# A change to a kernel

A Trainium2 kernel in raw Bass. Each change is traced through the code before it is run; then its result is given, and at the end why.

## The inputs

From the reference program:

~~~python
kernel_name = 'mk_gps_d1_gnn_r8_9af66a'
~~~

The reference program's inputs, by name, type and shape:

~~~text
x: float32 [12500, 256]
src: int32 [200000]
dst: int32 [200000]
edge_weight: float32 [200000]
L0_gnn_W_l: float32 [256, 256]
L0_gnn_b_l: float32 [256]
L0_gnn_W_r: float32 [256, 256]
L0_mix_Wq: float32 [256, 256]
L0_mix_Wk: float32 [256, 256]
L0_mix_Wv: float32 [256, 256]
L0_mix_Wm: float32 [256, 256]
L0_mix_W1: float32 [512, 512]
L0_mix_W2: float32 [512, 256]
L0_mix_g1: float32 [256]
L0_mix_b1: float32 [256]
L0_mix_g2: float32 [256]
L0_mix_b2: float32 [256]
L0_ffn_attention_mask: float32 [8, 1, 1, 512]
L0_ffn_wr: float32 [256, 1]
L0_ffn_br: float32 [1]
L0_ffn_w1: float32 [256, 1024]
L0_ffn_b1: float32 [1024]
L0_ffn_w2: float32 [1024, 256]
L0_ffn_b2: float32 [256]
~~~

## The kernel

This version passes the check below. Parts that the changes do not touch are left out, as marked.

~~~python
import numpy as np
import concourse.bass as bass
from concourse import mybir
from contextlib import ExitStack
f32 = mybir.dt.float32
f16 = mybir.dt.float16
f32r = mybir.dt.float32r
i32 = mybir.dt.int32
ALU = mybir.AluOpType
ACT = mybir.ActivationFunctionType
AX = mybir.AxisListType
P = 128
N, D, E = 12500, 256, 200000
NBLK = -(-N // P)
NPAD = NBLK * P
LASTROWS = N - (NBLK - 1) * P
NSUP = NBLK // 2
SB = 2 * P
TPG = 4
GE = TPG * P
KG, MG = 2, 6
NG = NSUP * (KG + MG)
RING = 6
# ... lines 24 to 26 left out
CH = -(-NG // P)
LASTC = FULLG - (CH - 1) * P
PADNODE = NPAD - 1
HEADS = 8
DH = D // HEADS
HPC = P // DH
LN_EPS, ATT_EPS = 1e-5, 1e-6
HF = 4 * D
KK = max(1, N // 2) - 1
# ... lines 36 to 47 stand in the diff
LNS, LNT = 4, 3
OHN = 4
GPAD = (NG * GE - E) // P
NBATCH = NBLK // BPB
LASTCUT = ((0, 4), (4, BPB))
GROW = 2 * D + 4
GRING, GBANKS, LRING = 4, 4, 3
GCH = 7
NFIRST = 30
GCOEF = 4
AGW = D + 1
assert NBLK % 2 == 0 and NSEL % 2 == 1 and NBLK % BPB == 0 and NBLK % PCH == 0 and NG * GE >= E and NG <= CH * P
assert NSUP % GCH == 0 and 0 < LASTC < P and KG * 3 == RING and MG == RING and MFULL % 2 == 0
def past(i, k):
    return not isinstance(i, int) or i >= k
# ... lines 63 to 77 left out
def alone(eng, stood):
    eng.sem_inc(stood, 1)
# ... lines 80 to 84 left out
    def link(self, ins):
        self.n += 1
        ins.then_inc(self.sem, 1)
        self.eng.wait_ge(self.sem, self.base + self.n)
def build(nc, x, src, dst, W_l, b_l, W_r, Wq, Wk, Wv, Wm, W1, W2, g1, b1, g2, b2, wr, br, w1, fb1, w2, fb2, out):
    ds = bass.ds
    ctx = ExitStack()
    with ctx:
        def sb(name, shape, dt=f32):
            return ctx.enter_context(nc.sbuf_tensor(name, shape, dt))
        def sem(name):
            return ctx.enter_context(nc.semaphore(name))
        xtab = nc.dram_tensor("xtab", (NPAD, 2 * D), f16, kind="Internal").ap()
        bounds_d = nc.dram_tensor("bounds_d", (CH * P, 2), i32, kind="Internal").ap()
# ... lines 99 to 107 left out
        def flat(v):
            return v.rearrange("p a b -> p (a b)")
# ... lines 110 to 117 left out
        gath_raw = sb("gath_raw", [P, RING * TPG * GROW // 2])
# ... lines 119 to 134 left out
        wtok = sb("wtok", [P, NBLK])
# ... lines 136 to 148 left out
        iotaf = sb("iotaf", [P, P])
        blkbase = sb("blkbase", [P, NBLK + 1])
        pcol = sb("pcol", [P, 1])
# ... lines 152 to 164 left out
        work = sb("work", [P, 7184])
# ... lines 166 to 168 left out
        def part(base, a, shape):
            n = int(np.prod(shape))
            v = base[:, a:a + n]
            if len(shape) == 2:
                v = v.rearrange("p (a b) -> p a b", a=shape[0])
            if len(shape) == 3:
                v = v.rearrange("p (a b c) -> p a b c", a=shape[0], b=shape[1])
            return v
        ps = ctx.enter_context(nc.psum_tensor("ps", [P, 8, 512], f32))
        BA, BB, BC, BD, BE, BF, BG = range(7)
# ... lines 179 to 181 left out
        def bank(b, shape=(2, 256)):
            return part(ps[:, b, :], 0, shape)
        cst = sem("cst")
        stood = sem("stood")
        wts_in = sem("wts_in")
        wlr_in = sem("wlr_in")
        ffw_in = sem("ffw_in")
# ... lines 189 to 216 left out
        grp_used = sem("grp_used")
# ... lines 218 to 280 left out
        base_out = sem("base_out")
        coef_set = sem("coef_set")
        coef_out = sem("coef_out")
        s_cnt = sem("s_cnt")
        s_tot = sem("s_tot")
        s_tab_set = sem("s_tab_set")
        s_in_col = sem("s_in_col")
        s_lane = sem("s_lane")
        s_a = sem("s_a")
        s_mm = sem("s_mm")
        s_idx = sem("s_idx")
        fstage = [sem(f"fstage{i}") for i in range(FSLOTS)]
        f_in = [sem(f"f_in{i}") for i in range(FSLOTS)]
        f_T_ps = sem("f_T_ps")
        f_wh = sem("f_wh")
        f_wl = sem("f_wl")
# ... lines 297 to 309 left out
        ln_t = [gath_raw[:, s * BPB * D:(s + 1) * BPB * D].bitcast(f16).rearrange("p (b c) -> p b c", c=2 * D)
# ... lines 311 to 315 left out
        kx = [part(work, 512 * s, (2, D)) for s in range(3)]
        kxn = part(work, 1536, (2, D))
        kxT = [part(work, 2048 + 512 * s, (2, SB)) for s in range(3)]
        kmin = part(work, 3584, (2, D))
        kk_s = part(work, 4096, (2, D))
        vaug = part(work, 4608, (2, 2, P + 1))
        qmin = part(work, 5136, (2, SB))
        qout = [part(work, 5648 + 512 * s, (2, SB)) for s in range(3)]
        mx = [part(work, 512 * s, (2, D)) for s in range(2)]
        mxT = [part(work, 1024 + 512 * s, (2, SB)) for s in range(2)]
        mq = [part(work, 2048 + 512 * s, (2, SB)) for s in range(2)]
        mmsgT = part(work, 3072, (2, SB))
        mynT = part(work, 3584, (2, SB))
        mmsg = myn = part(work, 4096, (2, D))
        mh1 = part(work, 4608, (4, SB))
        mr = [part(work, 5632 + 512 * s, (2, D)) for s in range(2)]
        gr = [part(work, 512 * s, (2, D)) for s in range(4)]
        glin = [part(lin_raw, 2 * D + 4 * D * s, (2, 2 * D)) for s in range(LRING)]
        gma = [part(work, 2048 + 512 * s, (2, D)) for s in range(2)]
        gaT = [part(work, 3072 + 512 * s, (2, SB)) for s in range(2)]
        gx = [agg[:, 2 * i:2 * i + 2, 0:D] for i in range(NSUP)]
        ident_r = lin_raw[:, 0:P]
        gkeep = gath_raw[:, 512 * GRING:512 * GRING + 2560]
        gmv = part(gkeep, 0, (NBLK, 2))
        gf, gb, gg, gdot, gve, grc = (gkeep[:, 256 + 128 * k:256 + 128 * k + NBLK] for k in range(6))
        gcoef = part(gkeep, 1024, (NBLK, GCOEF))
        gsum = gkeep[:, 1500:1501]
        gjunk = part(gkeep, 1536, (2, D))
        lin_h = [part(flat(wkv_s[:, :, :]), 512 * s, (2, D)).bitcast(f32r) for s in range(2)]
        lin_l = [wq_s[:, :, :], part(work, 6656, (2, D))]
        raw_i = work[0:1, 3584:3584 + 2 * NG].bitcast(i32)
        raw_f = work[0:1, 5648:5648 + 2 * NG].rearrange("o (g k) -> o g k", k=2)
        raw_c, raw_n = (work[0:1, a:a + NG - 1] for a in (6480, 5136))
# ... lines 349 to 371 stand in the diff
        frow = [part(pool2, 2048 + 1024 * k, (2, 2 * D)) for k in range(FSLOTS)]
        f_xh = [part(pool2r, 5120 + 512 * k, (2, SB)) for k in range(FSLOTS)]
        f_xl = [part(pool2r, 14848 + 512 * k, (2, SB)) for k in range(FSLOTS)]
        fo = [part(pool2, 6656 + 512 * k, (2, D)) for k in range(FSLOTS)]
        fh = part(pool2, 8192, (HF // P, SB))
        f_junk = part(pool2, 10240, (2, D))
        fw1_s = part(pool2, 10752, (2, HF))
        fw2_s = part(pool2, 10752 + 2 * HF, (HF // P, D))
        fh_h = part(pool2r, 16384, (HF // P, SB))
        fw1_h = part(pool2r, 20480, (2, HF))
        fw2_h = part(pool2r, 20480 + 2 * HF, (HF // P, D))
        fh_l = part(pool2r, 8192, (HF // P, SB))
        fw1_l = part(pool2r, 10752, (2, HF))
        fw2_l = part(pool2r, 10752 + 2 * HF, (HF // P, D))
        def seg_values(eng, etype, g0, n):
            table = bnd[0:1, :, :].rearrange("o g k -> o (g k)")
            ap = table[0:1, 3 * g0:3 * g0 + 3 * n] if isinstance(g0, int) else table[0:1, ds(g0 * 3, 3 * n)]
# ... lines 389 to 394 left out
        def m_first(i):
            return KG * NSUP + MG * i - (max(0, i - MFULL) if isinstance(i, int) else 0)
        def m_groups(i):
            return MG - 1 if isinstance(i, int) and i >= MFULL else MG
        def place(g):
            return g % RING, g // RING
        def m_place(i, t):
            if isinstance(i, int):
# ... lines 403 to 405 left out
        tail = list(range(NG - TAIL, NG))
# ... lines 407 to 409 left out
        later_loads = [(wm_s[:, :, :], Wm.rearrange("(k p) n -> p k n", p=P)),
                       (w1_s[:, :, :], W1.rearrange("(k p) n -> p k n", p=P)),
                       (w2_s[:, :, :], W2.rearrange("(k p) n -> p k n", p=P)),
                       (bl_s[:, :], b_l.unsqueeze(0).to_broadcast([P, D])),
                       (g2_s[:, :], g2.unsqueeze(0).to_broadcast([P, D])),
                       (b2_s[:, :], b2.unsqueeze(0).to_broadcast([P, D])),
                       (fb2_s[:, :], fb2.unsqueeze(0).to_broadcast([P, D])),
                       (wr_s[:, :], wr.rearrange("d o -> o d").to_broadcast([P, D])),
                       (br_s[:, :], br.unsqueeze(0).to_broadcast([P, 1])),
# ... lines 419 to 421 left out
        def bcast(v, n, w=D):
            return v.unsqueeze(1).to_broadcast([P, n, w])
        block = ctx.enter_context(nc.Block())
        @block.sync
        def _(e):
# ... lines 427 to 465 left out
            e.dma_start(raw_i, bounds_d[0:NG, :].rearrange("(o g) k -> o (g k)", o=1)).then_inc(bnd_in, 16)
# ... lines 467 to 469 left out
            def k_io(i, s, j):
# ... lines 471 to 475 left out
                e.dma_start(turned(xt_d, i), flat(kxT[s])).then_inc(xt_out[s], 16)
                e.wait_ge(k_Q, i + 1)
                e.dma_start(turned(q_d, i), flat(qout[s])).then_inc(q_out[s], 16)
# ... lines 479 to 483 left out
            def m_load(i, s):
                e.dma_start(mx[s], rows(x, 2 * i)).then_inc(m_x_in[s], 16)
                e.dma_start(flat(mq[s]), turned(q_d, i)).then_inc(m_q_in[s], 16)
            def m_load_xT(i, s):
                e.dma_start(flat(mxT[s]), turned(xt_d, i)).then_inc(m_xT_in[s], 16)
            m_load(0, 0)
            m_load_xT(0, 0)
            def l_store(i, s):
                e.wait_ge(l_lo, i + 1)
                to = turned(lin_d, i)
                e.dma_start(to[:, 0:2 * D], flat(lin_h[s].bitcast(f32))).then_inc(l_out[s], 16)
                e.dma_start(to[:, 2 * D:4 * D], flat(lin_l[s])).then_inc(l_out[s], 16)
            def m_io(i, s, j):
# ... lines 497 to 501 left out
                if past(i, 2):
                    e.wait_ge(m_r, i - 1)
                    e.dma_start(turned(r_d, i - 2), flat(mr[s])).then_inc(r_out[s], 16)
# ... lines 505 to 512 left out
            e.dma_start(turned(r_d, NSUP - 2), flat(mr[(NSUP - 2) % 2])).then_inc(r_out[(NSUP - 2) % 2], 16)
            def g_load(i):
                s = i % GRING
                e.dma_start(flat(gr[s]), turned(r_d, i)).then_inc(g_in[s], 16)
# ... lines 517 to 525 left out
            e.dma_start(turned(r_d, NSUP - 1), flat(mr[(NSUP - 1) % 2])).then_inc(r_out[(NSUP - 1) % 2], 16)
            def g_store(p):
                e.wait_ge(g_base, p + 1)
                e.dma_start(rows(out, 2 * p), gx[p]).then_inc(base_first if p < NFIRST else base_out, 16)
# ... lines 530 to 538 left out
            e.wait_ge(base_first, 16 * NFIRST)
            e.wait_ge(g_ma, NSUP)
            e.wait_ge(g_T_ps, NSUP)
            e.dma_start(fw1_s, w1.rearrange("(k p) n -> p k n", p=P)).then_inc(ffw_in, 16)
            e.dma_start(fw2_s, w2.rearrange("(k p) n -> p k n", p=P)).then_inc(ffw_in, 16)
            e.wait_ge(coef_set, 1)
            e.dma_start(coef_d.rearrange("(p b) k -> p (b k)", p=P), flat(gcoef)).then_inc(coef_out, 16)
# ... lines 546 to 548 left out
        def _(e):
# ... lines 550 to 559 left out
            e.affine_select(out=hm, in_=ones[:, :].rearrange("p (h d) -> p h d", d=DH), compare_op=ALU.is_ge, fill=0.0,
                            base=0, pattern=[[-DH, P // DH], [0, DH]], channel_multiplier=1).then_inc(cst, 1)
            e.wait_ge(cst, 5)
            e.affine_select(out=hm, in_=hm, compare_op=ALU.is_ge, fill=0.0,
                            base=DH - 1, pattern=[[DH, P // DH], [0, DH]], channel_multiplier=-1).then_inc(cst, 1)
            e.affine_select(out=lastvalid[:, :], in_=ones[:, 0:1], compare_op=ALU.is_gt, fill=0.0,
                            base=LASTROWS, pattern=[[0, 1]], channel_multiplier=-1).then_inc(cst, 1)
            e.iota(iotaf[:, :], pattern=[[1, P]], base=0, channel_multiplier=0,
# ... lines 568 to 570 left out
            e.iota(pcol[:, :], pattern=[[0, 1]], base=0, channel_multiplier=1,
# ... lines 572 to 582 left out
            for g in range(NG):
                s = g % RING
                if g >= RING:
                    e.wait_ge(grp_used, g - RING + 1)
                    alone(e, stood)
                for t in range(TPG):
                    if g * TPG + t >= NG * TPG - GPAD:
                        continue
                    e.indirect_dma_start(
                        out=gath[:, TPG * s + t, 0:2 * D], out_offset=None, in_=xtab[:, :],
                        in_offset=bass.IndirectOffsetOnAxis(ap=srcI[:, g, t:t + 1], axis=0)
# ... lines 594 to 598 left out
            for i in range(NSUP):
                if i >= LRING:
                    e.wait_ge(g_ps, i - LRING + 1)
                    alone(e, stood)
                e.dma_start(flat(glin[i % LRING]), turned(lin_d, i)).then_inc(lin_in[i % LRING], 16)
            e.wait_ge(s_idx, 1)
            e.wait_ge(base_first, 16 * NFIRST)
            e.wait_ge(base_out, 16 * (NSUP - NFIRST))
            e.wait_ge(coef_out, 16)
            def f_gather(i, s, n):
                c = sel_idx[:, ds(2 * i, n), :] if not isinstance(i, int) else sel_idx[:, 2 * i:2 * i + n, :]
                e.tensor_copy(fstg[s][:, 0:n, :], c).then_inc(fstage[s], 1)
            def f_io(i, s, j):
                end = isinstance(i, int) and i == FSTEPS - 1
                n, r = (1, LASTSEL) if end else (2, P)
                if past(i, FSLOTS):
                    e.wait_ge(f_out[s], 32 * j)
                    alone(e, stood)
                f_gather(i, s, n)
                e.wait_ge(fstage[s], j + 1)
                alone(e, stood)
                for u in range(n):
                    e.indirect_dma_start(out=frow[s][0:r, u, D:2 * D], out_offset=None, in_=out[:, :],
                                         in_offset=bass.IndirectOffsetOnAxis(ap=fstg[s][0:r, u, 0:1], axis=0)
                                         ).then_inc(f_in[s], 16)
                    e.indirect_dma_start(out=fco[s][0:r, u, :], out_offset=None, in_=coef_d[:, :],
                                         in_offset=bass.IndirectOffsetOnAxis(ap=fstg[s][0:r, u, 1:2], axis=0)
                                         ).then_inc(f_in[s], 16)
                if past(i, 2):
                    scatter(i - 2, (s + 1) % FSLOTS, 2, P)
            def scatter(i, s, n, r):
                e.wait_ge(f_o, i + 1)
                alone(e, stood)
                for u in range(n):
                    e.indirect_dma_start(out=out[:, :], in_=fo[s][0:r, u, :], in_offset=None,
                                         out_offset=bass.IndirectOffsetOnAxis(ap=fstg[s][0:r, u, 0:1], axis=0)
                                         ).then_inc(f_out[s], 16)
# ... lines 636 to 639 left out
        def _(e):
# ... lines 641 to 650 left out
            def ln_stats(m):
# ... lines 652 to 656 left out
                alone(e, stood)
# ... lines 658 to 662 left out
                v.reciprocal(ln_rc, ln_ve).then_inc(ln_var, 1)
            def ln_shift(m):
                e.wait_ge(ln_rstd, m + 1)
                c = slice(m * BPB, (m + 1) * BPB)
                v.scalar_tensor_tensor(out=nmr[:, c], in0=mv[:, :, 0], scalar=-1.0, in1=rstd[:, c],
                                       op0=ALU.mult, op1=ALU.mult).then_inc(ln_tab, 1)
            def ln_low(m):
                e.wait_ge(ln_hi, m + 1)
                t = ln_t[m % LNT]
                v.tensor_tensor(t[:, :, D:2 * D], ln_x[m], t[:, :, 0:D], ALU.subtract).then_inc(ln_lo, 1)
            def ln_low_last(m):
                t = ln_t[m % LNT]
                for h, (a, z) in enumerate(LASTCUT):
                    e.wait_ge(ln_hi, m + 1 + h)
                    v.tensor_tensor(t[:, a:z, D:2 * D], ln_x[m][:, a:z, :], t[:, a:z, 0:D], ALU.subtract).then_inc(ln_lo, 1)
            def dst_chunk(c):
                n = min(P, NG - c * P)
# ... lines 680 to 691 left out
            v.tensor_reduce(lo_hi[:, :, 0], edges_f[:, 1, :, :], AX.X, ALU.min).then_inc(bnd_found, 1)
            v.tensor_reduce(lo_hi[:, :, 1], edges_f[:, 1, :, :], AX.X, ALU.max).then_inc(bnd_found, 1)
# ... lines 694 to 704 left out
            v.tensor_scalar(res_s[:, :], rstd[:, :], 2.0, 1.0, ALU.mult, ALU.add).then_inc(res_set, 1)
            v.tensor_scalar(res_b[:, :], nmr[:, :], 2.0, None, ALU.mult).then_inc(res_set, 1)
# ... lines 707 to 712 left out
            for k in range(2):
                v.memset(ps[:, BG + k, 0:AGW], 0.0).then_inc(seg_added, 1)
            v.tensor_copy(ps[:, BF, 0:P], iotaf[:, :]).then_inc(iota_ps, 1)
# ... lines 716 to 733 left out
            def one_hot(g, b, p, columns):
                e.wait_ge(seg_done, p + 1)
                c = dsts[:, g * TPG:(g + 1) * TPG] if isinstance(g, int) else dsts[:, ds(g * TPG, TPG)]
                shape = [P, TPG, P]
                v.scalar_tensor_tensor(out=onehots[:, ds(p % OHN * TPG, TPG), :],
                                       in0=ps[:, columns:columns + 1, 0:P].to_broadcast(shape),
                                       scalar=blkbase[:, ds(b, 1)], in1=c.unsqueeze(2).to_broadcast(shape),
                                       op0=ALU.add, op1=ALU.is_equal).then_inc(oh_ready, 1)
            def add_before():
# ... lines 743 to 747 left out
                v.tensor_scalar(own_sum, nought[:, :].unsqueeze(1).to_broadcast([P, 1, AGW]), 1.0, None, ALU.mult).then_inc(seg_added, 1)
# ... lines 749 to 785 left out
            v.tensor_copy(ps[:, BA, 0:P], iotaf[:, :]).then_inc(iota_ps, 1)
# ... lines 787 to 798 left out
            def norm_stats(src, k, var_sem, base):
# ... lines 800 to 809 left out
                v.reciprocal(ln_c2[k], ln_v2[k]).then_inc(var_sem, 1)
# ... lines 811 to 819 left out
            def l_even(i, s, j):
# ... lines 821 to 823 left out
                v.tensor_tensor(lin_l[s], bank(BD), bcast(bl_s[:, :], 2), ALU.add).then_inc(l_ev, 1)
            def l_low(i, s):
                e.wait_ge(l_hi, i + 1)
                v.tensor_tensor(lin_l[s].bitcast(f32r), lin_l[s], lin_h[s].bitcast(f32), ALU.subtract).then_inc(l_lo, 1)
            def m_body(i, s, j):
# ... lines 829 to 840 left out
                for c in range(2):
                    a = c * (2 * P + HPC)
                    last = v.tensor_scalar(mden[:, :].rearrange("p (u c h) -> p u c h", u=2, c=2)[:, :, c, :],
                                           ps[:, BB:BC + 1, a:a + HPC], ATT_EPS, 1.0 / N, ALU.add, ALU.mult)
                own.link(last)
                own.link(v.reciprocal(mden[:, :], mden[:, :]))
                heads = (lambda t: t.rearrange("p u (h d) -> p u h d", d=DH))
                v.tensor_tensor(heads(mmsg), heads(ps[:, BB:BC + 1, HPC:HPC + D]),
                                mden[:, :].rearrange("p (u h) -> p u h", u=2).unsqueeze(3).to_broadcast([P, 2, HEADS, DH]),
                                ALU.mult).then_inc(m_msg, 1)
                seg(g0 + 1, BA, *spans[1])
# ... lines 852 to 855 left out
                for t in range(2, 4):
                    seg(g0 + t, BA, *spans[t])
                e.wait_ge(m_y_ps, i + 1)
                norm_stats(bank(BC), 0, m_v1, ch)
                seg(g0 + 4, BA, *spans[4])
                if past(i, 1):
                    l_even(i - 1, 1 - s, j - 1 + s)
                for t in range(5, m_groups(i)):
                    seg(g0 + t, BA, *spans[t])
# ... lines 865 to 868 left out
            for t, g in enumerate(tail):
                seg(g, BA, *seg_values(e, mybir.EngineType.DVE, g, 1)[0])
# ... lines 871 to 881 left out
            e.wait_ge(grp_used, NG)
# ... lines 883 to 885 left out
            add_before()
            k = e.snap(full)
            e.wait_ge(seg_added, k + 2)
            base = own_m + 10 * NSUP
            own.at(base)
# ... lines 891 to 904 stand in the diff
                e.wait_ge(g_in[i % GRING], 16 * (i // GRING) + 16)
                e.wait_ge(g_ps, i + 1)
                v.scalar_tensor_tensor(out=x, in0=bank(GP[i % GBANKS]), scalar=0.0, in1=gr[i % GRING],
                                       op0=ALU.max, op1=ALU.add).then_inc(g_s, 1)
                e.wait_ge(g_s, i + 1)
# ... lines 910 to 912 left out
                for u in range(2):
                    last = v.bn_aggr(gmv[:, 2 * i + u, :], ln_st[i % 2][:, u, :])
                own.link(last)
            def g_scale(q):
                b = slice(2 * GCH * q, 2 * GCH * q + 2 * GCH)
                own.link(v.tensor_scalar(gve[:, b], gmv[:, b, 1], LN_EPS, None, ALU.add))
                v.reciprocal(grc[:, b], gve[:, b]).then_inc(g_v, 1)
            def g_affine(q):
                b = slice(2 * GCH * q, 2 * GCH * q + 2 * GCH)
                e.wait_ge(g_f, q + 1)
                v.scalar_tensor_tensor(out=gb[:, b], in0=gmv[:, b, 0], scalar=-1.0, in1=gf[:, b], op0=ALU.mult, op1=ALU.mult)
                v.tensor_scalar(gg[:, b], gf[:, b], 1.0, None, ALU.add).then_inc(g_c, 1)
            def g_dot(i):
                for u in range(2):
                    last = v.tensor_tensor_reduce(out=gjunk[:, u, :], in0=gx[i][:, u, :], in1=wr_s[:, :], scale=1.0,
                                                  scalar=0.0, op0=ALU.mult, op1=ALU.add,
                                                  accum_out=gdot[:, 2 * i + u:2 * i + u + 1])
# ... lines 930 to 939 left out
            own.link(v.tensor_scalar(gsum, gsum, -1.0, None, ALU.mult))
            own.link(v.scalar_tensor_tensor(out=gdot, in0=gmv[:, :, 0], scalar=gsum, in1=gdot, op0=ALU.mult, op1=ALU.add))
            own.link(v.tensor_tensor(gdot, gdot, gf, ALU.mult))
            own.link(v.tensor_scalar(wtok[:, :], gdot, br_s[:, 0:1], None, ALU.add))
            lastw = wtok[:, NBLK - 1:NBLK]
            own.link(v.tensor_scalar(small[:, 0:1], lastvalid[:, :], 1.0, 3.4e38, ALU.subtract, ALU.mult))
# ... lines 946 to 997 stand in the diff
                e.wait_ge(s_tot, n + 1)
            ranked(NDIG + 1)
            own.link(v.tensor_scalar(s_left, ps[:, BA, 0:1], -1.0, float(KK), ALU.mult, ALU.add))
            own.link(v.scalar_tensor_tensor(out=s_ties, in0=ps[:, BC, 0:NBLK], scalar=s_left, in1=s_eq,
                                            op0=ALU.is_lt, op1=ALU.mult))
            v.tensor_tensor(s_sel, s_ties, s_gt, ALU.add).then_inc(s_cnt, 1)
            ranked(NDIG + 3)
            own.link(v.scalar_tensor_tensor(out=s_rk, in0=s_sel, scalar=-8192.0, in1=ps[:, BC, 0:NBLK],
                                            op0=ALU.mult, op1=ALU.add))
            v.tensor_scalar(s_rcol, s_rk, 7, None, ALU.arith_shift_right)
            own.link(v.tensor_scalar(s_rpos, s_rk, P - 1, None, ALU.bitwise_and))
            v.tensor_copy(s_col, s_rcol)
            own.link(v.tensor_copy(s_pos, s_rpos))
            for c in range(NPCH):
# ... lines 1012 to 1024 stand in the diff
            own.link(v.tensor_scalar(s_blk, ps[:, BD, NSEL:2 * NSEL], float(P), None, ALU.mult))
# ... lines 1026 to 1034 stand in the diff
                    e.wait_ge(f_h_ps, 4 * (i - FSLOTS + 1))
                v.tensor_tensor(f_xl[s], bank(BA), f_xh[s].bitcast(f32), ALU.subtract).then_inc(f_xT, 1)
            def f_norm(i, s, j):
                n = 1 if isinstance(i, int) and i == FSTEPS - 1 else 2
                e.wait_ge(f_in[s], 64 * j + 32 * n)
                for u in range(n):
                    last = v.tensor_scalar(frow[s][:, u, 0:D], frow[s][:, u, D:2 * D], fco[s][:, u, 0:1], fco[s][:, u, 1:2],
                                           ALU.subtract, ALU.mult)
# ... lines 1043 to 1048 stand in the diff
                    f_norm(i + 1, (s + 1) % FSLOTS, j + (s + 1) // FSLOTS)
                for h in range(4):
                    e.wait_ge(f_hh, 4 * i + h + 1)
                    c = slice(2 * h, 2 * h + 2)
                    v.tensor_tensor(fh_l[:, c, :], fh[:, c, :], fh_h[:, c, :].bitcast(f32), ALU.subtract).then_inc(f_h, 1)
                if not (isinstance(i, int) and i == FSTEPS - 1):
# ... lines 1055 to 1058 left out
                v.tensor_tensor(f_junk[:, 0:n, :], bank(BF)[:, 0:n, :], bcast(fb2_s[:, :], n), ALU.add).then_inc(f_yb, 1)
# ... lines 1060 to 1062 left out
                for u in range(n):
                    last = v.scalar_tensor_tensor(out=fo[s][:, u, :], in0=f_junk[:, u, :], scalar=fco[s][:, u, 2:3],
                                                  in1=frow[s][:, u, D:2 * D], op0=ALU.mult, op1=ALU.add)
# ... lines 1066 to 1068 left out
        def _(e):
            a = nc.scalar
            own = Chain(e, own_act)
            def src_chunk(c):
                n = min(P, NG - c * P)
                e.wait_ge(tr_ps, c + 1)
                a.activation(srcI[:, c * P:c * P + n, :],
                             bank(c % 8, (TPG, P)).rearrange("p t g -> p g t")[:, 0:n, :], ACT.Copy).then_inc(src_ev, 1)
# ... lines 1077 to 1079 left out
            def ln_norm(m, p, z):
                for k in range(p, z):
                    c = slice(m * BPB + k, m * BPB + k + 1)
                    last = a.activation(ln_x[m][:, k, :], ln_x[m][:, k, :], ACT.Identity, bias=nmr[:, c], scale=rstd[:, c])
                last.then_inc(ln_xn, 1)
            def ln_high(m, p, z, n):
                e.wait_ge(ln_xn, n)
                a.activation(ln_t[m % LNT][:, p:z, 0:D], ln_x[m][:, p:z, :], ACT.Copy).then_inc(ln_hi, 1)
# ... lines 1088 to 1116 left out
            a.activation(kxT[0], bank(BA), ACT.Copy).then_inc(k_xnT, 1)
            def k_body(i, s, j):
# ... lines 1119 to 1136 left out
                if more:
# ... lines 1138 to 1141 left out
                    a.activation(kxT[s1], bank(BA), ACT.Copy).then_inc(k_xnT, 1)
# ... lines 1143 to 1145 left out
            def m_relu(i):
                for h in range(2):
# ... lines 1148 to 1150 left out
                    a.activation(mh1[:, 2 * h:2 * h + 2, :], bank(BD + h), ACT.Relu).then_inc(m_h1, 1)
            def m_normed(to, of, k, base, done):
                own.at(base)
                own.link(a.activation(ln_f2[k], ln_c2[k], ACT.Sqrt))
                for u in range(2):
                    last = a.activation(ln_b2[k][:, u:u + 1], ln_ng[k][:, u:u + 1], ACT.Copy,
                                        scale=ln_f2[k][:, u:u + 1])
# ... lines 1158 to 1162 left out
            def l_high(i, s):
                e.wait_ge(l_ev, i + 1)
                a.activation(lin_h[s], lin_l[s], ACT.Copy).then_inc(l_hi, 1)
# ... lines 1166 to 1168 left out
            def m_body(i, s, j):
# ... lines 1170 to 1174 left out
                a.activation(mmsgT, bank(BB), ACT.Copy).then_inc(m_msgT, 1)
# ... lines 1176 to 1178 left out
                for c in range(2):
                    last = a.activation(mynT[:, c, :], bank(BB)[:, c, :], ACT.Identity,
                                        bias=b1_s[:, c:c + 1], scale=g1_s[:, c:c + 1])
# ... lines 1182 to 1185 left out
                for u in range(2):
                    k = 2 * i + u
                    c = slice(k, k + 1) if isinstance(k, int) else ds(k, 1)
                    last = a.activation(mr[s][:, u, :], mx[s][:, u, :], ACT.Identity, bias=res_b[:, c], scale=res_s[:, c])
# ... lines 1190 to 1195 left out
            a.activation(ident_r, ident[:, :], ACT.Copy).then_inc(g_id, 1)
            l_high(NSUP - 1, (NSUP - 1) % 2)
            m_norm2(NSUP - 1, 4 * NSUP - 2)
            def g_means(i, s):
                for u in range(2):
                    c = ds(2 * i + u, 1) if not isinstance(i, int) else slice(2 * i + u, 2 * i + u + 1)
                    last = a.activation(gma[s][:, u, :], agg[:, c, 0:D], ACT.Copy, scale=rcnt[:, c])
                last.then_inc(g_ma, 1)
            def g_turned(i, s):
# ... lines 1205 to 1207 left out
                a.activation(gaT[s], bank(G_T[s]), ACT.Copy).then_inc(g_aT, 1)
            def g_root(q):
                b = slice(2 * GCH * q, 2 * GCH * q + 2 * GCH)
                e.wait_ge(g_v, q + 1)
                a.activation(gf[:, b], grc[:, b], ACT.Sqrt).then_inc(g_f, 1)
            def g_out(p):
                e.wait_ge(g_c, p // GCH + 1)
                for u in range(2):
                    b = slice(2 * p + u, 2 * p + u + 1)
                    last = a.activation(gx[p][:, u, :], gx[p][:, u, :], ACT.Identity, bias=gb[:, b], scale=gg[:, b])
# ... lines 1218 to 1230 left out
                    g_means(i + 3, 1 - i % 2)
                if i % GCH == 1 and i > GCH:
                    g_root(i // GCH - 1)
                for p in base_rows(i, made):
                    g_out(p)
                    made += 1
            g_root(NSUP // GCH - 1)
            for p in range(made, NSUP):
                g_out(p)
            for c in range(NPCH):
# ... lines 1241 to 1247 stand in the diff
            a.activation(fw2_h, fw2_s, ACT.Copy).then_inc(f_wh, 1)
            def f_copy(i, s):
                e.wait_ge(f_T_ps, i + 1)
                if past(i, FSLOTS):
                    e.wait_ge(f_h_ps, 4 * (i - FSLOTS + 1))
                a.activation(f_xh[s], bank(BA), ACT.Copy).then_inc(f_xT_h, 1)
            f_copy(0, 0)
            def f_high(i, h):
                e.wait_ge(f_g, 4 * i + h + 1)
                a.activation(fh_h[:, 2 * h:2 * h + 2, :], fh[:, 2 * h:2 * h + 2, :], ACT.Copy).then_inc(f_hh, 1)
            def f_body(i, s, j):
# ... lines 1259 to 1267 left out
                if not (isinstance(i, int) and i == FSTEPS - 1):
# ... lines 1269 to 1271 left out
        def _(e):
# ... lines 1273 to 1299 left out
            def seg(slot, use, first, more, end):
                padded = max(0, (use * RING + slot + 1) * TPG - (NG * TPG - GPAD)) if isinstance(use, int) else 0
# ... lines 1302 to 1321 left out
                t.matmul(ps[0:1, ds(BG + k % 2, 1), USED_AT:USED_AT + 1], one, one, start=False, stop=True,
                         skip_group_check=True).then_inc(grp_used, 1)
# ... lines 1324 to 1329 left out
            transposes(BA, kxn).then_inc(k_xT_ps, 1)
# ... lines 1331 to 1339 left out
            def k_body(i, s, j):
# ... lines 1341 to 1355 left out
                if more:
                    e.wait_ge(k_xn, i + 2)
                    transposes(BA, kxn).then_inc(k_xT_ps, 1)
# ... lines 1359 to 1453 left out
            def g_linear(i):
# ... lines 1455 to 1458 left out
                for k in range(2):
                    t.matmul(flat(to), ident_r, glin[i % LRING][:, k, :], start=k == 0, stop=False, skip_group_check=True)
# ... lines 1461 to 1472 left out
                if i + 2 < NSUP:
                    g_turn(i + 2)
                g_linear(i + 1)
            e.wait_ge(s_tab_set, 1)
            for r in range(NDIG):
# ... lines 1478 to 1484 stand in the diff
                t.matmul(ps[0:NBLK, BB, 0:P], of, ones16, start=True, stop=True).then_inc(s_tot, 1)
                t.matmul(ps[:, BC, 0:NBLK], tri16, of, start=True, stop=False)
                e.wait_ge(s_cnt, n)
                t.matmul(ps[:, BC, 0:NBLK], s_held, tri16[0:NBLK, 0:NBLK], start=False, stop=True).then_inc(s_tot, 1)
            e.wait_ge(s_cnt, 2 * NDIG + 1)
            t.matmul(ps[:, BA, 0:1], ones[:, :], s_above, start=True, stop=True)
            rank_of(s_eq, 2 * NDIG + 2)
            e.wait_ge(s_cnt, 2 * NDIG + 3)
            rank_of(s_sel, 2 * NDIG + 4)
            for c in range(NPCH):
# ... lines 1495 to 1501 stand in the diff
            def f_T(i, s, j, n):
                e.wait_ge(f_ff, i + 1)
                if past(i, 1):
                    e.wait_ge(f_xT, i)
                for u in range(n):
                    for c in range(2):
                        last = t.transpose(bank(BA)[:, c, u * P:(u + 1) * P], frow[s][:, u, c * P:(c + 1) * P],
                                           ident[:, :])
                last.then_inc(f_T_ps, 1)
            f_T(0, 0, 0, 2)
            def split_products(to, left, right, start, stop):
# ... lines 1513 to 1519 stand in the diff
                e.wait_ge(f_xT, i + 1)
                for o_ in range(HF // P):
                    if past(i, 1) and o_ % 2 == 0:
                        e.wait_ge(f_g, 4 * i - 3 + o_ // 2)
                    for c in range(2):
                        cols = slice(o_ * P, (o_ + 1) * P)
                        last = split_products(bank(BB + o_ // 2)[:, o_ % 2, :],
                                              [w[:, c, cols] for w in (fw1_h, fw1_l)],
                                              [x_[s][:, c, :] for x_ in (f_xh, f_xl)], c == 0, c == 1)
                    if o_ % 2:
                        last.then_inc(f_h_ps, 1)
                if not end:
                    k = 1 if isinstance(i, int) and i == FSTEPS - 2 else 2
# ... lines 1533 to 1538 stand in the diff
                            e.wait_ge(f_h, 4 * i + c // 2 + 1)
                        last = split_products(bank(BF)[:, u, :], [h_[:, c, u * P:(u + 1) * P] for h_ in (fh_h, fh_l)],
                                              [w[:, c, :] for w in (fw2_h, fw2_l)], c == 0, c == HF // P - 1)
                last.then_inc(f_y_ps, 1)
            steps(e, f_body, FSTEPS, FSLOTS, 2)
_INS = {"x": "x", "src": "src", "dst": "dst", "W_l": "L0_gnn_W_l", "b_l": "L0_gnn_b_l", "W_r": "L0_gnn_W_r",
# ... lines 1545 to 1548 left out
def kernel(**inputs):
# ... lines 1550 to 1553 left out
    for name, key in _INS.items():
# ... lines 1555 to 1560 left out
        args[name] = nc.dram_tensor(f"{name}_in", a.shape, mybir.dt.from_np(a.dtype), kind="ExternalInput").ap()
# ... lines 1562 to 1565 left out
~~~

## The check

Each version is built for the chip and then run in the instruction-level simulator with its race detector on. The run must end, and the outputs must be finite and agree with the reference within bounds. A version can fail by a data race, a semaphore race, a deadlock, NaN or inf, wrong values, a read of memory that it has not written, or a refusal by the build. The simulator fills memory that was never written with NaN and refuses most reads of bytes that still belong to an earlier tile.

## Change 1, to the kernel above

~~~diff
--- before.py
+++ after.py
@@ -36,12 +36,11 @@
 NSEL = -(-KK // P)
 LASTSEL = KK - (NSEL - 1) * P
 DIGIT = 4
-HALFD = 16 // DIGIT
-NDIG = 2 * HALFD
+NDIG = 32 // DIGIT
 CAND = (1 << DIGIT) - 1
 PCH = 14
 NPCH = NBLK // PCH
-CHALF = (NPCH - NPCH // 2, NPCH // 2)
+CHALF = (NPCH // 2, NPCH - NPCH // 2)
 FSTEPS = -(-NSEL // 2)
 FSLOTS = 3
 BPB = 7
@@ -349,23 +348,28 @@
         pool2 = agg[:, :, :].rearrange("p b c -> p (b c)")
         pool2r = split_raw[:, :, :].rearrange("p b c -> p (b c)")
         topk = dstF[:, :, :].rearrange("p g t -> p (g t)")
-        s_tab = part(topk, 0, (HALFD, 16))[:, :, 0:CAND]
-        s_unit = part(topk, 64, (HALFD, 16))[:, :, 0:CAND]
-        s_cand, s_next, s_counts, s_got = (topk[:, a:a + CAND] for a in (128, 144, 160, 176))
-        s_found, s_prefix, s_left, s_above = (topk[:, a:a + 1] for a in (192, 193, 194, 195))
-        s_key, s_half = (topk[:, a:a + NBLK].bitcast(i32) for a in (300, 400))
-        s_hi, s_low, s_over, s_keys = (topk[:, a:a + NBLK] for a in (500, 600, 700, 800))
+        s_counts, s_got = (topk[:, a:a + CAND + 1] for a in (160, 176))
+        s_found, s_left, s_above = (topk[:, a:a + 1] for a in (192, 194, 195))
+        s_key, s_sign, s_nib = (topk[:, a:a + NBLK].bitcast(i32) for a in (300, 400, 500))
+        s_bits = topk[:, 800:800 + NBLK]
         s_rk, s_rcol, s_rpos = (topk[:, a:a + NBLK].bitcast(i32) for a in (900, 1000, 1100))
         s_blk, s_lan = (topk[:, a:a + NSEL] for a in (1200, 1264))
         topk16 = srcI[:, :, :].rearrange("p g t -> p (g t)").bitcast(f16)
-        iota16, tri16, ones16 = (topk16[:, a:a + P] for a in (0, 128, 256))
-        col16, blk16 = topk16[:, 384:384 + NSEL], topk16[:, 448:448 + NBLK]
+        tri16, ones16 = (topk16[:, a:a + P] for a in (128, 256))
+        blk16 = topk16[:, 448:448 + NBLK]
+        s_above_at, s_among = (topk16[:, a:a + NBLK] for a in (1472, 1584))
+        s_next = [topk16[:, a:a + NBLK] for a in (1696, 1808)]
+        s_dig = [topk16[:, 1920 + 112 * r:1920 + 112 * r + NBLK] for r in range(NDIG)]
+        rep16 = gath_raw[:, 0:2048].bitcast(f16)
+        cand_rep = part(rep16, 0, (CAND, NBLK))
+        lane_rep = part(rep16, 1472, (P, PCH))
+        col_rep = part(rep16, 3264, (NSEL, PCH))
         s_eq, s_gt, s_sel, s_ties = (topk16[:, a:a + NBLK] for a in (576, 704, 832, 960))
         s_col, s_pos = (topk16[:, a:a + NBLK] for a in (1088, 1216))
         s_held = topk16[0:NBLK, 1344:1344 + P]
         sel_idx = pool2[:, 1168:1168 + 2 * NSEL].bitcast(i32).rearrange("p (c k) -> p c k", k=2)
-        s_ge = work[:, 6144:6144 + NBLK * CAND // 2].bitcast(f16).rearrange("p (b k) -> p b k", k=CAND)
-        s_oh, s_is, s_pc = ([work[:, a + w * k:a + w * k + PCH * m // 2].bitcast(f16).rearrange("p (b m) -> p b m", b=PCH)
+        s_ge = work[:, 6144:6144 + NBLK * CAND // 2].bitcast(f16).rearrange("p (k b) -> p k b", k=CAND)
+        s_oh, s_is, s_pc = ([work[:, a + w * k:a + w * k + PCH * m // 2].bitcast(f16).rearrange("p (m b) -> p m b", b=PCH)
                              for k in range(2)] for a, w, m in ((0, 1024, P), (2048, 512, NSEL), (3072, 1024, 2 * NSEL)))
         fstg = [pool2[:, 1760 + 4 * k:1764 + 4 * k].bitcast(i32).rearrange("p (c k) -> p c k", k=2) for k in range(FSLOTS)]
         fco = [pool2[:, 1800 + 8 * k:1808 + 8 * k].rearrange("p (c k) -> p c k", k=GCOEF) for k in range(FSLOTS)]
@@ -891,14 +895,15 @@
             own.link(v.tensor_scalar(rcnt[:, :], agg[:, :, D], 1.0, None, ALU.max))
             v.reciprocal(rcnt[:, :], rcnt[:, :]).then_inc(agg_done, 1)
             v.tensor_reduce(gsum, wr_s[:, :], AX.X, ALU.add)
-            for r in range(HALFD):
-                step = float(1 << (16 - DIGIT * (r + 1)))
-                v.tensor_scalar(s_tab[:, r, :], iotaf[:, 1:CAND + 1], step, None, ALU.mult)
-                v.memset(s_unit[:, r, :], step)
-            v.tensor_copy(iota16, iotaf[:, :])
+            e.wait_ge(grp_used, NG)
+            def spread(ap, n, w):
+                return ap.unsqueeze(2).to_broadcast([P, n, w])
+            v.tensor_copy(cand_rep, spread(iotaf[:, 2:CAND + 2], CAND, NBLK))
+            v.tensor_copy(lane_rep, spread(iotaf[:, 0:P], P, PCH))
+            v.tensor_scalar(col_rep, spread(iotaf[:, 0:NSEL], NSEL, PCH), -64.0, None, ALU.add)
+            v.memset(s_counts[:, CAND:CAND + 1], 3.0e38)
             v.tensor_copy(tri16, tri[:, :])
             v.tensor_copy(ones16, ones[:, :])
-            v.tensor_scalar(col16, iotaf[:, 0:NSEL], -64.0, None, ALU.add)
             v.tensor_copy(blk16, iotaf[:, 0:NBLK]).then_inc(s_tab_set, 1)
             def g_sum(i):
                 x = gx[i]
@@ -946,52 +951,42 @@
             own.link(v.tensor_tensor(lastw, lastw, lastvalid[:, :], ALU.mult))
             own.link(v.tensor_tensor(lastw, lastw, small[:, 0:1], ALU.add))
             e.wait_ge(s_tab_set, 1)
-            own.link(v.tensor_scalar(s_hi, wtok[:, :], 0.0, None, ALU.add))
-            bits = s_hi.bitcast(i32)
-            own.link(v.tensor_scalar(s_half, bits, 31, -(1 << 31), ALU.arith_shift_right, ALU.bitwise_or))
-            own.link(v.tensor_tensor(s_key, bits, s_half, ALU.bitwise_xor))
-            own.link(v.tensor_scalar(s_half, s_key, 16, None, ALU.logical_shift_right))
-            v.tensor_scalar(s_key, s_key, 0xFFFF, None, ALU.bitwise_and)
-            own.link(v.tensor_copy(s_hi, s_half))
-            v.tensor_copy(s_low, s_key)
-            def coefficients():
-                v.tensor_copy(gcoef[:, :, 0], gmv[:, :, 0])
-                v.tensor_copy(gcoef[:, :, 2], wtok[:, :])
-                own.link(v.reciprocal(gve, gg))
-                v.tensor_tensor(gcoef[:, :, 1], gf, gve, ALU.mult).then_inc(coef_set, 1)
-            def search(keys, first):
-                v.memset(s_prefix, 0.0)
-                own.link(v.tensor_copy(s_cand, s_tab[:, 0, :]))
-                for r in range(HALFD):
-                    n = first + r
-                    for h in range(2):
-                        o, w = PCH * sum(CHALF[:h]), PCH * CHALF[h]
-                        v.tensor_tensor(s_ge[:, o:o + w, :], keys[:, o:o + w].unsqueeze(2).to_broadcast([P, w, CAND]),
-                                        bcast(s_cand, w, CAND), ALU.is_ge).then_inc(s_cnt, 1)
-                    if r + 1 < HALFD:
-                        v.tensor_scalar(s_next, s_tab[:, r + 1, :], s_prefix, None, ALU.add)
-                    if n == 0:
-                        coefficients()
-                    e.wait_ge(s_tot, n + 1)
-                    own.link(v.tensor_reduce(s_counts, part(ps[:, BA, :], 0, (PCH, CAND)).rearrange("p b k -> p k b"),
-                                             AX.X, ALU.add))
-                    own.link(v.tensor_scalar(s_got, s_counts, float(KK), None, ALU.is_ge, ALU.add,
-                                             accum_out=s_found))
-                    if r + 1 < HALFD:
-                        own.link(v.scalar_tensor_tensor(out=s_cand, in0=s_unit[:, r, :], scalar=s_found, in1=s_next,
-                                                        op0=ALU.mult, op1=ALU.add))
-                    own.link(v.scalar_tensor_tensor(out=s_prefix, in0=s_unit[:, r, 0:1], scalar=s_found, in1=s_prefix,
-                                                    op0=ALU.mult, op1=ALU.add))
-            search(s_hi, 0)
-            v.tensor_scalar(s_over, s_hi, s_prefix, 65536.0, ALU.is_gt, ALU.mult)
-            own.link(v.tensor_scalar(s_low, s_low, 1.0, None, ALU.add))
-            own.link(v.scalar_tensor_tensor(out=s_keys, in0=s_hi, scalar=s_prefix, in1=s_low,
-                                            op0=ALU.is_equal, op1=ALU.mult))
-            own.link(v.scalar_tensor_tensor(out=s_keys, in0=s_keys, scalar=-1.0, in1=s_over,
-                                            op0=ALU.add, op1=ALU.add))
-            search(s_keys, HALFD)
-            v.tensor_scalar(s_gt, s_keys, s_prefix, None, ALU.is_gt, ALU.add, accum_out=s_above)
-            v.tensor_scalar(s_eq, s_keys, s_prefix, None, ALU.is_equal).then_inc(s_cnt, 1)
+            own.link(v.tensor_scalar(s_bits, wtok[:, :], 0.0, None, ALU.add))
+            bits = s_bits.bitcast(i32)
+            own.link(v.tensor_scalar(s_sign, bits, 31, -(1 << 31), ALU.arith_shift_right, ALU.bitwise_or))
+            own.link(v.tensor_tensor(s_key, bits, s_sign, ALU.bitwise_xor))
+            def digit(r):
+                own.link(v.tensor_scalar(s_nib, s_key, 32 - DIGIT * (r + 1), CAND, ALU.logical_shift_right, ALU.bitwise_and))
+                own.link(v.tensor_scalar(s_dig[r], s_nib, 1.0, None, ALU.add))
+            def over(ap, n):
+                return ap.unsqueeze(1).to_broadcast([P, n, ap.shape[1]])
+            digit(0)
+            token = s_dig[0]
+            for r in range(NDIG):
+                for h in range(2):
+                    b = slice(PCH * sum(CHALF[:h]), PCH * sum(CHALF[:h + 1]))
+                    v.tensor_tensor(s_ge[:, :, b], over(token[:, b], CAND), cand_rep[:, :, b], ALU.is_ge).then_inc(s_cnt, 1)
+                if r + 1 < NDIG:
+                    digit(r + 1)
+                if r == 0:
+                    v.tensor_copy(gcoef[:, :, 0], gmv[:, :, 0])
+                if r == 1:
+                    v.tensor_copy(gcoef[:, :, 2], wtok[:, :])
+                if r == 2:
+                    own.link(v.reciprocal(gve, gg))
+                if r == 3:
+                    v.tensor_tensor(gcoef[:, :, 1], gf, gve, ALU.mult).then_inc(coef_set, 1)
+                e.wait_ge(s_tot, r + 1)
+                own.link(v.tensor_reduce(s_counts[:, 0:CAND], part(ps[:, BA, :], 0, (CAND, PCH)), AX.X, ALU.add))
+                own.link(v.tensor_scalar(s_got, s_counts, float(KK), None, ALU.is_ge, ALU.add, accum_out=s_found))
+                if r + 1 < NDIG:
+                    v.scalar_tensor_tensor(out=s_among, in0=token, scalar=s_found, in1=s_dig[r + 1],
+                                           op0=ALU.is_equal, op1=ALU.mult)
+                    own.link(v.tensor_scalar(s_above_at, token, s_found, 2.0 * (CAND + 1), ALU.is_gt, ALU.mult))
+                    token = s_next[r % 2]
+                    own.link(v.tensor_tensor(token, s_among, s_above_at, ALU.add))
+            v.tensor_scalar(s_gt, token, s_found, None, ALU.is_gt, ALU.add, accum_out=s_above)
+            v.tensor_scalar(s_eq, token, s_found, None, ALU.is_equal).then_inc(s_cnt, 1)
             def ranked(n):
                 e.wait_ge(s_tot, n)
                 v.tensor_copy(s_held, ps[0:NBLK, BB, 0:P]).then_inc(s_cnt, 1)
@@ -1012,13 +1007,10 @@
                 k, b = c % 2, slice(c * PCH, (c + 1) * PCH)
                 if c >= 2:
                     e.wait_ge(s_mm, c - 1)
-                v.tensor_tensor(s_is[k], bcast(col16, PCH, NSEL), s_col[:, b].unsqueeze(2).to_broadcast([P, PCH, NSEL]),
-                                ALU.is_equal).then_inc(s_in_col, 1)
-                v.tensor_tensor(s_oh[k], bcast(iota16, PCH, P), s_pos[:, b].unsqueeze(2).to_broadcast([P, PCH, P]),
-                                ALU.is_equal)
+                v.tensor_tensor(s_is[k], col_rep, over(s_col[:, b], NSEL), ALU.is_equal).then_inc(s_in_col, 1)
+                v.tensor_tensor(s_oh[k], lane_rep, over(s_pos[:, b], P), ALU.is_equal)
                 e.wait_ge(s_in_col, c + 1)
-                v.tensor_tensor(s_pc[k][:, :, NSEL:2 * NSEL], s_is[k], blk16[:, b].unsqueeze(2).to_broadcast([P, PCH, NSEL]),
-                                ALU.mult).then_inc(s_a, 1)
+                v.tensor_tensor(s_pc[k][:, NSEL:2 * NSEL, :], s_is[k], over(blk16[:, b], NSEL), ALU.mult).then_inc(s_a, 1)
             e.wait_ge(s_mm, NPCH)
             e.wait_ge(base_first, 16 * NFIRST)
             e.wait_ge(base_out, 16 * (NSUP - NFIRST))
@@ -1026,9 +1018,9 @@
             v.tensor_scalar(s_lan, ps[:, BD, 0:NSEL], float(NBLK), None, ALU.mult)
             own.link(v.tensor_tensor(sel_idx[:, :, 0], s_blk, ps[:, BD, 0:NSEL], ALU.add))
             v.tensor_tensor(sel_idx[:, :, 1], s_lan, ps[:, BD, NSEL:2 * NSEL], ALU.add).then_inc(s_idx, 1)
-            e.wait_ge(f_wh, 2)
+            e.wait_ge(f_in[0], 32)
+            e.wait_ge(f_wh, 1)
             v.tensor_tensor(fw1_l, fw1_s, fw1_h.bitcast(f32), ALU.subtract).then_inc(f_wl, 1)
-            v.tensor_tensor(fw2_l, fw2_s, fw2_h.bitcast(f32), ALU.subtract).then_inc(f_wl, 1)
             def f_low_x(i, s):
                 e.wait_ge(f_xT_h, i + 1)
                 if past(i, FSLOTS):
@@ -1043,6 +1035,8 @@
                 last.then_inc(f_ff, 1)
             f_norm(0, 0, 0)
             f_low_x(0, 0)
+            e.wait_ge(f_wh, 2)
+            v.tensor_tensor(fw2_l, fw2_s, fw2_h.bitcast(f32), ALU.subtract).then_inc(f_wl, 1)
             def f_body(i, s, j):
                 n = 1 if isinstance(i, int) and i == FSTEPS - 1 else 2
                 if not (isinstance(i, int) and i == FSTEPS - 1):
@@ -1241,7 +1235,7 @@
                 e.wait_ge(s_in_col, c + 1)
                 if c >= 2:
                     e.wait_ge(s_mm, c - 1)
-                a.activation(s_pc[c % 2][:, :, 0:NSEL], s_is[c % 2], ACT.Copy, scale=pcol[:, 0:1]).then_inc(s_lane, 1)
+                a.activation(s_pc[c % 2][:, 0:NSEL, :], s_is[c % 2], ACT.Copy, scale=pcol[:, 0:1]).then_inc(s_lane, 1)
             e.wait_ge(ffw_in, 32)
             e.wait_ge(base_out, 16 * (NSUP - NFIRST))
             a.activation(fw1_h, fw1_s, ACT.Copy).then_inc(f_wh, 1)
@@ -1478,7 +1472,7 @@
                 for c in range(NPCH):
                     if c in (0, CHALF[0]):
                         e.wait_ge(s_cnt, 2 * r + 1 + (c > 0))
-                    last = t.matmul(ps[:, BA, 0:PCH * CAND], ones16, flat(s_ge[:, c * PCH:(c + 1) * PCH, :]),
+                    last = t.matmul(part(ps[:, BA, :], 0, (CAND, PCH)), ones16, s_ge[:, :, c * PCH:(c + 1) * PCH],
                                     start=c == 0, stop=c == NPCH - 1)
                 last.then_inc(s_tot, 1)
             def rank_of(of, n):
@@ -1495,7 +1489,7 @@
                 e.wait_ge(s_a, c + 1)
                 e.wait_ge(s_lane, c + 1)
                 for k in range(PCH):
-                    last = t.matmul(ps[:, BD, 0:2 * NSEL], s_oh[c % 2][:, k, :], s_pc[c % 2][:, k, :],
+                    last = t.matmul(ps[:, BD, 0:2 * NSEL], s_oh[c % 2][:, :, k], s_pc[c % 2][:, :, k],
                                     start=c == 0 and k == 0, stop=c == NPCH - 1 and k == PCH - 1, skip_group_check=True)
                 last.then_inc(s_mm, 1)
             e.wait_ge(ffw_in, 32)
@@ -1513,7 +1507,7 @@
                 for k, (l, r) in enumerate(((0, 0), (0, 1), (1, 0))):
                     last = t.matmul(to, left[l], right[r], start=start and k == 0, stop=stop and k == 2)
                 return last
-            e.wait_ge(f_wl, 2)
+            e.wait_ge(f_wl, 1)
             def f_body(i, s, j):
                 end = isinstance(i, int) and i == FSTEPS - 1
                 n = 1 if end else 2
@@ -1533,6 +1527,8 @@
                     f_T(i + 1, (s + 1) % FSLOTS, j + (s + 1) // FSLOTS, k)
                 if past(i, 1):
                     e.wait_ge(f_yb, i)
+                else:
+                    e.wait_ge(f_wl, 2)
                 for u in range(n):
                     for c in range(HF // P):
                         if u == 0 and c % 2 == 0:
~~~

### Trace

1. Hunks, in order.
   - Constants: NDIG = 32 // 4 = 8, as before; CHALF goes from (4, 3) to (3, 4).
   - Views: `s_counts`/`s_got` become 16 wide. New are `s_bits`, `s_sign`, `s_nib` (topk), `s_among`, `s_above_at`, `s_next`, `s_dig` (topk16) and `cand_rep`, `lane_rep`, `col_rep` (gath_raw 0:2048). `s_ge`, `s_oh`, `s_is`, `s_pc` become element-major, block-minor.
   - Setup: fills the replicated tables and a 3.0e38 sentinel, after an added wait on grp_used.
   - Search: one 8-round loop over 4-bit digits; coefficients are spread over rounds 0 to 3.
   - Selection one-hots: new layout on DVE, ScalarE and PE.
   - Final phase: DVE waits on `f_in[0]` 32 and `f_wh` 1 before `fw1_l`; `fw2_l` moves after `f_low_x(0, 0)`; PE waits `f_wl` 1, then 2.

2. Sizes. N = 12500 gives NBLK = 98, NSUP = 49, NPCH = 7, KK = 6249, NSEL = 49 and NG = 392. In rep16 (4096 halves), `cand_rep` takes 0:1470, `lane_rep` 1472:3264 and `col_rep` 3264:3950. `gkeep` starts at float 2048, so nothing overlaps it. In topk16, `s_held` ends at 1472, `s_above_at` at 1570, `s_among` at 1682, `s_next` at 1794 and 1906, and `s_dig[7]` at 2704 + 98 = 2802. The source indices suggest 392 * 4 words, or 3136 halves; the allocation line is left out. `s_ge` ends at 6144 + 735 = 6879 of 7184.

3. Are gath_raw bytes still in use when the tables are written? `gr` is in work and `glin` in lin_raw. The gathers' last reader is PE, and `e.wait_ge(grp_used, NG)` stands before the copies. That orders each gather and each PE read. The unseen lines might hold another view, but no printed one is alive in 0:2048.

4. Digit arithmetic. `s_nib` is a shift by 28, 24, ..., 0 and a mask of 15, both raw-bit operations. `s_dig[r]` is that value plus 1, so 1..16, exact in f16. Candidates are `iotaf[:, 2:CAND + 2]` = 2..16. Counts for j = 0..14 are tokens >= j + 2, and `s_counts[:, 15]` = 3.0e38 always passes. So `s_found` is 1 plus the number of met candidates, the digit plus one. Tokens above become 32, equal ones take the next digit, and lower ones become 0. With at least KK tokens >= 1 in the next round, the invariant holds. The last round gives `s_gt` and `s_eq` properly.

5. Does the 16-wide `s_got` read the sentinel after its write? The memset precedes `blk16`, which carries `s_tab_set`, and DVE waits for `s_tab_set` 1 before the search. The reduce writes only 0:15. The sentinel survives all rounds.

6. Rounds on the semaphores. Round 0: DVE increments `s_cnt` to 1 after columns 0:42 and 2 after 42:98. PE waits for 1 at c = 0 and, with CHALF[0] = 3, for 2 at c = 3, column 42. Round 3 uses 7 and 8; round 7 uses 15 and 16. `s_tot` r + 1 precedes the next write of `s_ge`, and the linked reduce of BA precedes the next `s_cnt`. `s_eq` makes 17 = 2 * NDIG + 1, as PE waits.

7. Same-engine reads after writes. `s_among` is unlinked, but the later `s_above_at` in the same FIFO is linked before `token` is formed. `s_next[r % 2]` is never the token being read. `digit` links both instructions. Extra links run through `own`, which counts them at build time; the dynamic parts of `f_body` that might rebase it are left out.

8. Matmul shapes. Out is `(CAND, PCH)` = 15 by 14 = 210 floats in BA, moving `s_ge[:, :, 14c:14c+14]` is also 15 by 14, and the reduce over X leaves 15. For selection, `s_oh[:, :, k]` is 128 by 128 and `s_pc[:, :, k]` 128 by 98, both stepping 14 elements in the free dimension. PE takes partitions from dim 0 alone, so this is a legal free-dimension stride. `over(s_col[:, b], NSEL)` is [P, 49, 14], equal to `col_rep`.

9. Coefficients. Round 3 issues `gcoef[:, :, 1]` with `coef_set`; components 0 and 2 were written earlier, with linked instructions between. PE needs no coefficient before `s_tot` 3, so no cycle arises.

10. Final phase weights. PE reads `fw1_l` after `f_wl` 1. In the first trip `past(0, 1)` is false, so it waits `f_wl` 2 before `fw2_l`. Both increments come from DVE in order. `fw2_l` has its own `e.wait_ge(f_wh, 2)`. These close.

11. The remaining addition is `e.wait_ge(f_in[0], 32)`. Who increments `f_in[0]`? In `f_io(0, 0, 0)`, n = 2, so `for u in range(n)` issues four indirect DMAs: row u=0, coefficients u=0, row u=1, coefficients u=1, each `.then_inc(f_in[s], 16)`. The total for the slot is 64, and nothing in the loop waits between them.

12. Can 32 be met by different increments? The Trainium skill's page on DMA bandwidth and descriptors states that a DMA's 16 comes from up to 16 engines that finish independently, and that two DMAs in flight sharing one semaphore let a later one's early completions fill the count of an earlier one. So 32 may be the first two gathers whole, or a mixture of parts of all four. The issuing queue's order gives no completion order.

13. Do other waits take such a share? `f_norm` waits `64 * j + 32 * n`: 64 for the first slot, and for the last step, n = 1, exactly the two DMAs outstanding. `base_first` and `base_out` are separate semaphores, so the first 30 stores are awaited whole. `ffw_in` is awaited at its full 32. Among printed DMA waits, the new one alone stops halfway through unordered issues.

14. Does any data hang on it? The next reads are `fw1_s` and `fw1_h`, covered by `f_wh` 1; `frow` is read only after 64. Values stay right, and gathers do come (`s_idx` was incremented just before), so no hang. The ambiguity is in the wait itself, which suffices for a semaphore race.

15. Weighing: search, layouts, tables and weight splitting close. The one fault met is the halfway wait on `f_in[0]`, present on every schedule, since all four gathers are issued without any ordering against it. The forecast is that the race detector reports a semaphore race there; the residual doubt is whether it treats gathers of one queue as ordered.

Verdict before the run: it fails with a semaphore race (chance of passing: 32 in 100).

### Result

The version failed with a semaphore race.

~~~text
SemaphoreRace: DVE (I-16850) waits for semaphore $237 f_in0 >= 32, which can be met by Pool (I-6234) (incremented it to 16), Pool (I-6237) (incremented it to 32) and also by Pool (I-6240) (incremented it to 48), Pool (I-6243) (incremented it to 64): on hardware the wait may pass after either.
~~~

## Trying a fix

Steps 11 and 12 found it: `e.wait_ge(f_in[0], 32)` is DVE I-16850, and the gathers of `f_io(0, 0, 0)` are Pool I-6234, I-6237, I-6240 and I-6243, raising `f_in0` to 16, 32, 48 and 64. Only their full total, 64, is unambiguous.

~~~diff
--- before.py
+++ after.py
@@ -1019,5 +1019,5 @@
             own.link(v.tensor_tensor(sel_idx[:, :, 0], s_blk, ps[:, BD, 0:NSEL], ALU.add))
             v.tensor_tensor(sel_idx[:, :, 1], s_lan, ps[:, BD, NSEL:2 * NSEL], ALU.add).then_inc(s_idx, 1)
-            e.wait_ge(f_in[0], 32)
+            e.wait_ge(f_in[0], 64)
             e.wait_ge(f_wh, 1)
             v.tensor_tensor(fw1_l, fw1_s, fw1_h.bitcast(f32), ALU.subtract).then_inc(f_wl, 1)
~~~

At 64 all four gathers are counted. The slot's next gathers follow `f_out[0]` and `f_o`, hence this DVE wait. `f_norm(0, 0, 0)` already needs 64 before its reads, and the gathers need neither `fw1_l` nor `f_wl`, so no cycle appears. Keeping the wait still holds `fw1_l` behind the first gathers. The remaining doubt is a hidden fault in the moved weight splits or unseen lines of the last phase. Chance of passing: 88 in 100.

The patched version passed the check.

The run confirms that a wait for all four gathers removes the race, though the patched version was not run on a chip. The patch cures the fault. It gives up any start of the `fw1_l` subtract before all four gathers have landed. Dropping the wait would also remove this race, since `f_norm(0, 0, 0)` waits for the full count; that version was not run. That the slot's next gathers follow this wait through `f_o` rests on its increment, likely on DVE in left-out lines.

## Why change 1 failed

The rule, from the message and the Trainium skill's DMA page, is that shares of later DMAs can fill an earlier one's count, so a partial sum names no pair of gathers. Before the change, the first printed DVE wait on this slot was the one in `f_norm`, which asks for the whole sum.

On a chip (not run) the printed lines show no harm. The subtract reads `fw1_s` and `fw1_h`, which `e.wait_ge(f_wh, 1)` covers, and `f_norm` reads `frow` and `fco` only after 64. An early pass would change timing alone.

The trace in hindsight. Steps 11 and 12 decided it and hold. Step 13 set the wait against `64 * j + 32 * n`, and step 14 rightly found no data behind it. The failing run settles the doubt of step 15: for this wait, the checker does not take the increments of these four gathers of one queue as ordered. Steps 2, 3 and 7 leaned on left-out lines (the `srcI` allocation, other views of `gath_raw`, the rebasing of `own`). The patched version passed with those parts unchanged, so the check found no fault there.

To carry over. When a wait is added on a semaphore that several DMAs increment, list the increments that it counts. Every other increment must be ordered after the wait or after the counted ones. If one is ordered after neither, the threshold names no particular DMA, even if the next instruction reads none of their data.
